# A change to a kernel

A Trainium2 kernel in raw Bass. Each change is traced through the code before it is run; then its result is given, and at the end why.

## The inputs

From the reference program:

~~~python
kernel_name = 'mk_decoder_postln_d2_seqx_r8_857a95'
~~~

The reference program's inputs, by name, type and shape:

~~~text
x: float32 [32, 128, 128]
ctx_1024: float32 [32, 77, 128]
L0_attn_Wp: float32 [128, 256]
L0_attn_bp: float32 [256]
L0_attn_g1: float32 [4, 256]
L0_attn_Whg: float32 [4, 256, 768]
L0_attn_bhg: float32 [4, 768]
L0_attn_Wo: float32 [4, 384, 256]
L0_attn_bo: float32 [4, 256]
L0_attn_g2: float32 [4, 256]
L0_attn_gf: float32 [256]
L0_attn_Wf: float32 [256, 128]
L0_attn_bf: float32 [128]
L0_xattn_Wq: float32 [128, 128]
L0_xattn_bq: float32 [128]
L0_xattn_Wk: float32 [128, 128]
L0_xattn_bk: float32 [128]
L0_xattn_Wv: float32 [128, 128]
L0_xattn_bv: float32 [128]
L0_xattn_Wo: float32 [128, 128]
L0_xattn_bo: float32 [128]
L0_xattn_w1: float32 [64, 3]
L0_xattn_b1: float32 [64]
L0_xattn_w2: float32 [64, 64]
L0_xattn_b2: float32 [64]
L0_xattn_w3: float32 [1, 64]
L0_xattn_b3: float32 [1]
L0_ffn_signatures_raw: float32 [64, 128]
L0_ffn_knot_values: float32 [8]
L0_ffn_temperature: float32 [1]
L0_ffn_compress_w1: float32 [128, 32]
L0_ffn_compress_b1: float32 [32]
L0_ffn_compress_w2: float32 [32, 2]
L0_ffn_compress_b2: float32 [2]
L0_ffn_spline_w1: float32 [64, 2, 16]
L0_ffn_spline_b1: float32 [64, 16]
L0_ffn_spline_w2: float32 [64, 16, 1]
L0_ffn_spline_b2: float32 [64, 1]
L0_ffn_directions: float32 [64, 128]
L0_ffn_norm_gamma: float32 [128]
L0_ffn_norm_beta: float32 [128]
L0_ffn_output_scale: float32 [1]
L1_attn_adaptive_scale: float32 [16]
L1_attn_Wq: float32 [1024, 128]
L1_attn_bq: float32 [1024]
L1_attn_Wk: float32 [1024, 128]
L1_attn_bk: float32 [1024]
L1_attn_Wv: float32 [1024, 128]
L1_attn_bv: float32 [1024]
L1_attn_Wo: float32 [128, 1024]
L1_attn_bo: float32 [128]
L1_attn_gamma: float32 [128]
L1_attn_beta: float32 [128]
L1_xattn_W_Q: float32 [128, 128]
L1_xattn_b_Q: float32 [128]
L1_xattn_W_K: float32 [128, 128]
L1_xattn_b_K: float32 [128]
L1_xattn_W_V: float32 [128, 128]
L1_xattn_b_V: float32 [128]
L1_xattn_W_O: float32 [128, 128]
L1_xattn_b_O: float32 [128]
L1_ffn_w_gate: float32 [128, 8]
L1_ffn_w_expert: float32 [128, 128]
L1_ffn_b_expert: float32 [128]
~~~

## The kernel

This version passes the check below. Parts that the changes do not touch are left out, as marked.

~~~python
from contextlib import ExitStack
import numpy as np
import concourse.bass as bass
from concourse import mybir
F32 = mybir.dt.float32
I32 = mybir.dt.int32
U32 = mybir.dt.uint32
ALU = mybir.AluOpType
ACT = mybir.ActivationFunctionType
AX = mybir.AxisListType
P = 128
B = 32
T = 128
D = 128
NT = B * T
GB = 4
GROUP = GB * T
NG = NT // GROUP
S = 77
# ... lines 20 to 23 left out
class Count:
# ... lines 25 to 27 left out
    def after(self, i, k=1):
        return i * (self.per * self.weight) + (k + self.credits) * self.weight
    def free(self, i, n=0):
# ... lines 31 to 33 left out
class Tools:
# ... lines 35 to 40 left out
    def count(self, name, per=1, weight=1, credits=0):
        c = Count(self.ctx, self.nc, f"{self.tag}_{name}", per, weight, credits)
        self.numbers.append(c.sem.num)
        return c
    def clear_counts(self):
        numbers = sorted(self.numbers)
        with self.nc.Block() as block:
            @block.sync
            def _(sp):
                first = last = numbers[0]
                for n in numbers[1:] + [None]:
                    if n != last + 1:
                        sp.sem_clear(range(first, last + 1))
                        first = n
# ... lines 55 to 60 left out
        "mean": t.sb("mean", [P, P]),
# ... lines 62 to 89 left out
NL = 4
KH = HID // P
KI = DI // P
SIGMOIDS = "sigmoid_and_others"
TP = T + 1
def min_gru(nc, const, xT, x, Wp, bp, g1, Whg, bhg, Wo, bo, g2, gf, Wf, bf):
    with ExitStack() as ctx:
# ... lines 97 to 176 left out
        ORDER = []
        waiting = [("pre_stat", 0, 0, 0, 0)]
        for l in range(NL):
            for u in range(U):
                if u == 0:
                    lag, below = (0, l - 1) if l else (1, NL - 1)
                    nxt, above = 0, l
                else:
                    lag, below = 0, l
# ... lines 186 to 192 left out
                own = [[(kind, of, u, 0, 0) for kind in part] for part in extras]
                mix = [[("mix", lag, other, below, k)] for k in range(KI)]
                ORDER += mix[0] + waiting + mix[1] + mix[2] + [("post_square", lag, other, below, 0)]
# ... lines 196 to 228 left out
        with nc.Block() as block:
            @block.sync
            def _(sp):
# ... lines 232 to 244 left out
                ):
                    sp.dma_start(dst, src, allow_slow_non_contiguous=True).then_inc(loaded[NL].sem, DMA)
                with sp.Fori(0, ITER - 1) as i:
                    for u in range(U):
                        sp.wait_ge(x_turned[u].sem, x_turned[u].after(i))
                        src = x[bass.ds((i + 1) * (U * GB) + u * GB, GB)].rearrange("b t d -> t b d")
                        sp.dma_start(xin[u][:, :, :], src).then_inc(x_loaded[u].sem, DMA)
            @block.tensor
            def _(pe):
# ... lines 254 to 258 left out
                def step(kind, i, u, l, c):
# ... lines 260 to 288 left out
                    elif kind == "gate":
# ... lines 290 to 294 left out
                        pe.wait_ge(ghid_ready.sem, ghid_ready.free(i, n))
# ... lines 296 to 304 left out
                    elif kind == "mix":
                        pe.wait_ge(scan_ready.sem, scan_ready.after(i, chunk_no(u, l, c) + 1))
                        for m in range(KH):
                            if c == 0:
                                pe.wait_ge(out_free.sem, out_free.free(i, out_no(u, l, m)))
# ... lines 310 to 323 left out
                    elif kind == "end_stat2":
# ... lines 325 to 327 left out
                        mm(ps_stat[u][:, :], const["mean"][:, :], sq[u][:, 0, :], start=True, stop=True).then_inc(end_stat[u].sem, 1)
                run(pe, step)
            @block.scalar
            def _(act):
# ... lines 332 to 339 left out
                def inverse(u, i, k, stat, ln, done, bias, scale, shift):
                    act.wait_ge(stat[u].sem, stat[u].after(i, k))
                    f(lnr[u][:, :], ps_stat[u][:, :], ACT.Ln, bias=bias, scale=scale).then_inc(ln[u].sem, 1)
                    act.wait_ge(ln[u].sem, ln[u].after(i, k))
                    f(inv[u][:, :], lnr[u][:, :], ACT.Exp, bias=shift, scale=-0.5).then_inc(done[u].sem, 1)
                rms = (const["tiny"][:, :], RMS_SCALE, const["rms_bias"][:, :])
                def step(kind, i, u, l, c):
# ... lines 347 to 371 left out
                    elif kind == "rec":
# ... lines 373 to 375 left out
                        act.wait_ge(scan_ready.sem, scan_ready.free(i, n))
                        f(zgate[r][:, :], ps_gate[r][:, :], ACT.Sigmoid, bias=bhg_c[:, l, KI + c:KI + c + 1]).then_inc(z_ready.sem, 1)
                        f(sighid[r][:, :], ps_hid[r][:, :], ACT.Sigmoid, bias=bhg_c[:, l, c:c + 1]).then_inc(hid_ready.sem, 1)
# ... lines 379 to 384 left out
                    elif kind in ("load2", "load3"):
# ... lines 386 to 390 left out
                        f(hidden_chunk(u, i, m), ps_stat[u][:, :], ACT.Identity, bias=bp_c[:, m:m + 1]).then_inc(first_ready[u].sem, 1)
                    elif kind == "wf":
                        act.wait_ge(wf_mm[u].sem, wf_mm[u].after(i))
                        f(total[u][:, :], ps_stat[u][:, :], ACT.Identity, bias=bf_c[:, 0:1]).then_inc(total_ready[u].sem, 1)
# ... lines 395 to 408 left out
            def _(pool):
                def step(kind, i, u, l, c):
                    if kind == "rec":
# ... lines 412 to 414 left out
                        pool.wait_ge(scan_ready.sem, scan_ready.free(i, n))
# ... lines 416 to 501 left out
class Norm:
# ... lines 503 to 511 left out
    def mean(self, nc, pe, i, n):
        pe.wait_ge(self.y_ready.sem, self.y_ready.after(i, n + 1))
        nc.tensor.matmul(self.bank[:, :], self.const["mean"][:, :], self.y[:, :], start=True, stop=True).then_inc(self.mean_ready.sem, 1)
    def variance(self, nc, pe, i, n):
        pe.wait_ge(self.sq_ready.sem, self.sq_ready.after(i, n + 1))
        nc.tensor.matmul(self.bank[:, :], self.const["mean"][:, :], self.sq[:, :], start=True, stop=True).then_inc(self.var_ready.sem, 1)
# ... lines 518 to 523 left out
    def inverse(self, nc, act, i, n):
        act.wait_ge(self.var_ready.sem, self.var_ready.after(i, n + 1))
        nc.scalar.activation(self.logs[:, :], self.bank[:, :], ACT.Ln, bias=self.const["eps"][:, :]).then_inc(self.log_ready.sem, 1)
        act.wait_ge(self.log_ready.sem, self.log_ready.after(i, n + 1))
        nc.scalar.activation(self.inv[:, :], self.logs[:, :], ACT.Exp, scale=-0.5).then_inc(self.inv_ready.sem, 1)
# ... lines 529 to 539 left out
def load_transposed(nc, const, tag, pairs, bank):
    with ExitStack() as ctx:
        t = Tools(ctx, nc, tag)
        loads, fills, first = [], [], 0
        for dst, src in pairs:
# ... lines 545 to 554 left out
        with nc.Block() as block:
            def load(engine, which):
                for q in range(which, len(loads), 2):
                    at, n, src = loads[q]
                    if n == 1:
                        engine.dma_start(raw[0:src.shape[0], at, 0:src.shape[1]], src).then_inc(loaded[q].sem, DMA)
# ... lines 561 to 591 left out
def cross_attention(nc, const, tag, xT, context, wq, bq, wk, bk, wv, bv, wo, bo, turn, temper=None):
    with ExitStack() as ctx:
        t = Tools(ctx, nc, tag)
        TILE4 = 4
        ROWS = P // TILE4
        RING = 8 if temper else 2
        VRING = 4 if temper else 2
# ... lines 599 to 601 left out
        bias = {n: t.sb(f"b_{n}", [P, 1]) for n in "qko"}
# ... lines 603 to 608 left out
        kT = [t.sb(f"kT{r}", [P, GB * S]) for r in range(2)]
# ... lines 610 to 624 left out
        ps_s = t.ps("scores", [P, TILE4, 512])
# ... lines 626 to 683 left out
        def place(n, which, read):
# ... lines 685 to 687 left out
            kinds = ("t1", "t2") if at_[0] == "t12" else (at_[0],)
            return [(kind + "_out" * read, n // GB + at_[1], 0) for kind in kinds]
        ORDER = [("bo", 0, 0), ("bo_out", 0, 0)]
        for kind in ("context", "keys", "queries", "values"):
# ... lines 692 to 707 left out
        ORDER = [s for s in ORDER if 0 <= s[1] < (B if s[0] in PER_SEQ else NG)]
        MISC = {}
        for kind, n, _ in ORDER:
# ... lines 711 to 713 left out
        for kind, n, _ in ORDER:
# ... lines 715 to 721 left out
        with nc.Block() as block:
            @block.sync
            def _(sp):
# ... lines 725 to 728 left out
                for dst, src in loads:
                    sp.dma_start(dst, src).then_inc(loaded.sem, DMA)
                if temper:
                    sp.wait_ge(masked.sem, 1 + NPRE)
                    for dst, src in ((w1raw[:, :, :].rearrange("p a b -> p (a b)"), tw1.rearrange("a b -> (a b)").partition_broadcast(P)),
                                     (mb1[0:MLP, :], tb1.rearrange("(p a) -> p a", a=1)), (mb2[0:MLP, :], tb2.rearrange("(p a) -> p a", a=1)),
                                     (w3raw[0:MLP, :], tw3.rearrange("a p -> p a")), (mb3[:, :], tb3.partition_broadcast(P))):
                        sp.dma_start(dst, src, allow_slow_non_contiguous=True).then_inc(loaded.sem, DMA)
# ... lines 737 to 779 left out
        with nc.Block() as block:
# ... lines 781 to 787 left out
            def _(pe):
# ... lines 789 to 793 left out
                for kind, n, c in ORDER:
                    if kind == "bo":
                        mm(ps_m[:, 0:1], const["mean"][:, :], bias["o"][:, :], start=True, stop=True).then_inc(misc_mm.sem, 1)
# ... lines 797 to 866 left out
                    elif kind == "var":
                        misc(kind, n)
                        pe.wait_ge(sq_ready.sem, n + 1)
                        mm(ps_m[:, :], const["mean"][:, :], sq[:, :], start=True, stop=True).then_inc(misc_mm.sem, 1)
            @block.scalar
            def _(act):
# ... lines 873 to 876 left out
                for kind, n, c in ORDER:
# ... lines 878 to 882 left out
                    elif kind == "keys_out":
# ... lines 884 to 888 left out
                        f(kT[n % 2][:, :], ps_m[:, 0:GB * S], ACT.Identity, bias=bias["k"][:, :]).then_inc(misc_free.sem, 1)
                    elif kind == "queries_out":
# ... lines 891 to 895 left out
                        f(q[n % 2][:, :], ps_m[:, :], ACT.Identity, bias=bias["q"][:, :]).then_inc(misc_free.sem, 1)
                    elif kind == "soft":
# ... lines 898 to 900 left out
                        f(e1[n % 2][:, :, :], dist[:, n % RING, :, :], ACT.Exp, scale=DK ** -0.5).then_inc(e1_ready.sem, 1)
                    elif kind == "t1_out":
                        misc("t1", n)
                        f(g1[:, :], ps_m[:, 0:GB * H], ACT.Gelu, bias=mb1[:, :]).then_inc(g1_ready.sem, 1)
                        act.wait_ge(g1_ready.sem, n + 1)
                        act.sem_inc(misc_free.sem, 1)
                    elif kind == "t2_out":
                        misc("t2", n)
                        f(g2[:, :], ps_m[:, 0:GB * H], ACT.Gelu, bias=mb2[:, :]).then_inc(g2_ready.sem, 1)
# ... lines 910 to 912 left out
                    elif kind == "rate":
# ... lines 914 to 916 left out
                        f(rt[:, :], lt[:, :], ACT.Exp, bias=half[:, :], scale=-1.0).then_inc(rt_ready.sem, 1)
                    elif kind == "exp":
# ... lines 919 to 921 left out
                        else:
# ... lines 923 to 925 left out
                            f(probs[n % 2][:, :, :], dist[:, n % RING, :, :], ACT.Exp, scale=DK ** -0.5).then_inc(p_ready.sem, 1)
# ... lines 927 to 931 left out
                    elif kind == "logs" and n % 2:
# ... lines 933 to 935 left out
                        f(logz[:, :], ps_a[:, 2 * T:], ACT.Ln, bias=const["tiny"][:, :]).then_inc(logz_ready.sem, 1)
                        act.wait_ge(logz_ready.sem, n // 2 + 1)
                        f(rz[:, :], logz[:, :], ACT.Exp, scale=-1.0).then_inc(rz_ready.sem, 1)
# ... lines 939 to 941 left out
                    elif kind == "var_out":
                        misc("var", n)
                        f(logs[:, :], ps_m[:, :], ACT.Ln, bias=const["eps"][:, :]).then_inc(logs_ready.sem, 1)
                        act.wait_ge(logs_ready.sem, n + 1)
                        act.sem_inc(misc_free.sem, 1)
                        f(inv[:, :], logs[:, :], ACT.Exp, scale=-0.5).then_inc(inv_ready.sem, 1)
            @block.gpsimd
            def _(pool):
                for kind, n, c in ORDER:
# ... lines 951 to 977 left out
                    elif kind == "feat":
                        pool.wait_ge(z_ready.sem, n + 1)
                        pool.tensor_tensor(s2[:, :, :], s2[:, :, :], z1[:, :, :], ALU.mult).then_inc(small.sem, 1)
                        pool.wait_ge(small.sem, small_after["first", n])
# ... lines 982 to 987 left out
            def _(dve):
# ... lines 989 to 993 left out
                for kind, n, c in ORDER:
                    if kind == "bo_out":
                        misc("bo", n)
                        v.tensor_tensor(bias["o"][:, :], bias["o"][:, :], ps_m[:, 0:1], ALU.subtract).then_inc(misc_free.sem, 1)
                    elif kind == "values_out":
# ... lines 999 to 1001 left out
                        place = vpad[:, n % VRING, :, :, :].rearrange("p b h c -> p (b h c)").rearrange("p (x c) -> p x c", c=TILE4 * ROWS)
# ... lines 1003 to 1007 left out
                    elif kind == "scores":
# ... lines 1009 to 1014 left out
                        top = m[:, n, :].rearrange("p (r i) -> p r i", i=TILE4)
                        v.tensor_reduce(top, scored(), AX.X, ALU.max).then_inc(m_ready.sem, 1)
                        dve.wait_ge(m_ready.sem, n + 1)
                        v.tensor_tensor(dist[:, n % RING, :, :].rearrange("p (r i) s -> p r i s", i=TILE4), scored(),
                                        top.unsqueeze(3).broadcast_to([P, TILE4, TILE4, S]), ALU.subtract).then_inc(d_ready.sem, 1)
# ... lines 1020 to 1031 left out
                    elif kind == "mean":
# ... lines 1033 to 1036 left out
                        v.tensor_reduce(ks[:, :], kT[n % 2][:, :].rearrange("p (b s) -> p b s", b=GB), AX.X, ALU.add).then_inc(qks_ready.sem, 1)
# ... lines 1038 to 1048 left out
                    elif kind == "scale" and n % 2:
                        dve.wait_ge(rz_ready.sem, n // 2 + 1)
                        if n >= 2 * GB:
                            dve.wait_ge(misc_mm.sem, MISC["mix", n // GB - 2] + 1)
                        at = n // 2 % 2 * 2 * T
                        v.tensor_tensor(oT[n // GB % 2][:, at:at + 2 * T], ps_a[:, 0:2 * T], rz[:, :], ALU.mult).then_inc(o_ready.sem, 1)
                    elif kind == "mix_out":
# ... lines 1056 to 1058 left out
                        v.scalar_tensor_tensor(y[:, :], ps_m[:, :], bias["o"][:, 0:1], group(n), ALU.add, ALU.add).then_inc(y_ready.sem, 1)
# ... lines 1060 to 1065 left out
class DoubleNorm:
    def __init__(self, t, const, name, per, y, sq, logs, inv, bank, gamma, beta, y_credits=0):
        self.own = Norm(t, const, f"{name}_own", per, y, sq, logs, inv, bank, y_credits)
# ... lines 1069 to 1080 left out
    def gain(self, nc, dve, i, n, x):
        y = self.own.y[:, :]
        dve.wait_ge(self.own.inv_ready.sem, self.own.inv_ready.after(i, n + 1))
        nc.vector.scalar_tensor_tensor(y, y, self.gamma[:, 0:1], self.own.inv[:, :], ALU.mult, ALU.mult).then_inc(self.gained.sem, 1)
# ... lines 1085 to 1107 left out
def tile_ffn(nc, const, xT, raw, knots, temp, cw1, cb1, cw2, cb2, sw1, sb1, sw2, sb2, dirs, gamma, beta, scale):
    with ExitStack() as ctx:
# ... lines 1110 to 1112 left out
        NS = CLUSTERS + TILES
# ... lines 1114 to 1129 left out
        scale_c = t.sb("scale", [P, 1])
# ... lines 1131 to 1133 left out
        scores = t.sb("scores", [P, B, NS])
# ... lines 1135 to 1143 left out
        top = t.sb("top", [P, B])
# ... lines 1145 to 1173 left out
        with nc.Block() as block:
            @block.sync
            def _(sp):
# ... lines 1177 to 1183 left out
                for dst, src in loads:
                    sp.dma_start(dst, src).then_inc(loaded.sem, DMA)
# ... lines 1186 to 1213 left out
        with nc.Block() as block:
            @block.tensor
            def _(pe):
                mm = nc.tensor.matmul
                with pe.Fori(0, ITER) as i:
                    for u in range(U):
                        pe.wait_ge(xs_ready.sem, xs_ready.after(i, u + 1))
                        pe.wait_ge(sc_kept.sem, sc_kept.free(i, u))
# ... lines 1222 to 1224 left out
                        pe.wait_ge(hid_ready.sem, hid_ready.free(i, u))
                        mm(ps_b[u][0:COMP, :], w1[:, :], xs[u][:, :], start=True, stop=True).then_inc(hid_mm.sem, 1)
                    for u in range(U):
                        pe.wait_ge(hid_ready.sem, hid_ready.after(i, u + 1))
                        pe.wait_ge(comp_kept.sem, comp_kept.free(i, u))
# ... lines 1230 to 1233 left out
            def _(act):
                f = nc.scalar.activation
                with act.Fori(0, ITER) as i:
                    for u in range(U):
                        act.wait_ge(hid_ready.sem, hid_ready.free(i, u))
                        f(xs[u][:, :], group_of(xT, i, u, U), ACT.Copy).then_inc(xs_ready.sem, 1)
                    for u in range(U):
                        act.wait_ge(hid_mm.sem, hid_mm.after(i, u + 1))
                        act.wait_ge(comp_kept.sem, comp_kept.free(i, u))
                        f(hid[u][:, :], ps_b[u][0:COMP, :], ACT.Gelu, bias=b1[:, :]).then_inc(hid_ready.sem, 1)
            @block.vector
            def _(dve):
                v = nc.vector
                with dve.Fori(0, ITER) as i:
                    for u in range(U):
                        first = i * (U * GB) + u * GB
                        dve.wait_ge(sc_mm.sem, sc_mm.after(i, u + 1))
                        v.tensor_copy(scores[:, bass.ds(first, GB), :], ps_a[u][:, 0:GB * NS].rearrange("p (b n) -> p b n", b=GB)).then_inc(sc_kept.sem, 1)
                    for u in range(U):
                        first = i * (U * GB) + u * GB
# ... lines 1254 to 1258 left out
        with nc.Block() as block:
            @block.scalar
            def _(act):
# ... lines 1262 to 1264 left out
                f(e3, scores[:, :, 0:CLUSTERS], ACT.Exp, scale=nit[:, :]).then_inc(exp_ready.sem, 1)
                act.wait_ge(exp_asked.sem, 1)
                f(e3, mine[:, :, :], ACT.Exp, scale=nit[:, :]).then_inc(exp_ready.sem, 1)
# ... lines 1268 to 1307 left out
        norm = [DoubleNorm(t, const, f"ln{u}", 1, y[u], sq[u], logs[u], inv[u], ps_n[u], gamma_c, beta_c, y_credits=1)
                for u in range(U)]
        ORDER = []
# ... lines 1311 to 1324 left out
        with nc.Block() as block:
            @block.tensor
            def _(pe):
                mm, turn = nc.tensor.matmul, nc.tensor.transpose
                def step(kind, i, u):
                    if kind == "turn":
                        pe.wait_ge(oh_ready.sem, oh_ready.after(i, u + 1))
                        pe.wait_ge(norm[u].own.y_ready.sem, norm[u].own.y_ready.free(i))
# ... lines 1333 to 1340 left out
                    elif kind == "turn_weighed":
                        pe.wait_ge(ohm_ready.sem, ohm_ready.after(i, u + 1))
                        for b in range(GB):
                            last = turn(ps_c[u][:, b * T:(b + 1) * T], ohm[u][:, b, :], const["ident"][:, :])
# ... lines 1345 to 1348 left out
                    elif kind == "own_mean":
                        pe.wait_ge(norm[u].stream.log_ready.sem, norm[u].stream.log_ready.free(i))
                        norm[u].own.mean(nc, pe, i, 0)
                    elif kind == "own_variance":
                        norm[u].own.variance(nc, pe, i, 0)
                    elif kind == "mean":
                        norm[u].stream.mean(nc, pe, i, 0)
                    elif kind == "variance":
                        norm[u].stream.variance(nc, pe, i, 0)
                run(pe, step)
            @block.scalar
            def _(act):
                f = nc.scalar.activation
                nc.scalar.preload_act_table_set(LN_EXP)
                def step(kind, i, u):
                    if kind == "turn":
# ... lines 1365 to 1369 left out
                    elif kind == "own_square":
                        norm[u].own.square(nc, act, i, 0)
                    elif kind == "own_inverse":
                        norm[u].own.inverse(nc, act, i, 0)
                    elif kind == "square":
                        norm[u].stream.square(nc, act, i, 0)
                    elif kind == "inverse":
                        norm[u].stream.inverse(nc, act, i, 0)
                run(act, step)
            @block.vector
            def _(dve):
                v = nc.vector
                for u in range(U):
                    norm[u].give(dve)
                    xT_ready[u].give(dve)
                    norm[u].own.y_ready.give(dve)
                def step(kind, i, u):
                    first = i * (U * GB) + u * GB
                    if kind == "one_hot":
                        shape = [P, GB, CLUSTERS, TPC]
                        v.tensor_tensor(oh[u][:, :, 0:TILES].rearrange("p b (c j) -> p b c j", c=CLUSTERS),
                                        cluster[:, bass.ds(first, GB), :].unsqueeze(3).broadcast_to(shape),
                                        local[:, bass.ds(first, GB), :].unsqueeze(2).broadcast_to(shape), ALU.mult).then_inc(oh_ready.sem, 1)
                    elif kind == "weigh":
# ... lines 1394 to 1400 left out
                        c = lambda n: comp[:, bass.ds(first, GB), n:n + 1].broadcast_to([P, GB, GRID])
# ... lines 1402 to 1411 left out
                    elif kind == "sum":
                        dve.wait_ge(dir_mm.sem, dir_mm.after(i, u + 1))
                        dve.wait_ge(xT_ready[u].sem, xT_ready[u].free(i))
                        v.tensor_tensor(y[u][:, :], ps_a[u][:, :], group_of(xT, i, u, U), ALU.add).then_inc(norm[u].own.y_ready.sem, 1)
                    elif kind == "own_mean":
                        norm[u].own.centre(nc, dve, i, 0)
                    elif kind == "gain":
                        norm[u].gain(nc, dve, i, 0, group_of(xT, i, u, U))
                    elif kind == "mean":
                        norm[u].stream.centre(nc, dve, i, 0)
                    elif kind == "divide":
                        norm[u].stream.divide(nc, dve, i, 0, group_of(xT, i, u, U), xT_ready[u])
# ... lines 1424 to 1426 left out
INNER = H * HD
PAIRS = H // 2
HALF = 4
def self_attention(nc, const, xT, scale, wq, bq, wk, bk, wv, bv, wo, bo, gamma, beta):
    with ExitStack() as ctx:
        t = Tools(ctx, nc, "self")
        STEPS = GB * 2
        LAST = NG * STEPS
        w = {n: t.sb(f"w_{n}", [P, INNER]) for n in "qkvo"}
        bq_c, bk_c, bv_c, sc_c = (t.sb(n, [P, PAIRS]) for n in ("bq", "bk", "bv", "scale"))
        bo_c, gamma_c, beta_c = (t.sb(n, [P, 1]) for n in ("bo", "gamma", "beta"))
        mid = t.sb("mid", [P, PAIRS])
        ps_s = [t.ps(f"scores{r}", [P, 2, 512]) for r in range(2)]
# ... lines 1440 to 1442 left out
        qT = [t.sb(f"qT{r}", [P, PAIRS, GROUP]) for r in range(2)]
        kT = [t.sb(f"kT{r}", [P, PAIRS, GROUP]) for r in range(2)]
        vs = [t.sb(f"v{r}", [P, INNER]) for r in range(2)]
# ... lines 1446 to 1457 left out
        with nc.Block() as block:
            @block.sync
            def _(sp):
                cols = lambda a: a.rearrange("(n p) -> p n", p=P)
                loads = [(bq_c[:, :], cols(bq)), (bk_c[:, :], cols(bk)), (bv_c[:, :], cols(bv)), (bo_c[:, :], cols(bo)),
                         (gamma_c[:, :], cols(gamma)), (beta_c[:, :], cols(beta)),
                         (sc_c[0:HD, :], scale.rearrange("(c a) -> a c", a=2)[0:1, :].broadcast_to([HD, PAIRS])),
                         (sc_c[HD:P, :], scale.rearrange("(c a) -> a c", a=2)[1:2, :].broadcast_to([HD, PAIRS]))]
                for dst, src in loads:
                    sp.dma_start(dst, src, allow_slow_non_contiguous=True).then_inc(loaded.sem, DMA)
            @block.tensor
            def _(pe):
                pe.wait_ge(loaded.sem, 8 * DMA)
                nc.tensor.matmul(bank[0][:, 0:1], const["mean"][:, :], bo_c[:, :], start=True, stop=True).then_inc(bias_mm.sem, 1)
# ... lines 1472 to 1476 left out
            def _(dve):
# ... lines 1478 to 1484 left out
                nc.vector.tensor_scalar(sc_c[:, :], sc_c[:, :], HD ** -0.5, None, ALU.mult).then_inc(scaled.sem, 1)
                dve.wait_ge(scaled.sem, 3)
                nc.vector.tensor_tensor(bq_c[:, :], bq_c[:, :], sc_c[:, :], ALU.mult)
                dve.wait_ge(bias_mm.sem, 2)
                nc.vector.tensor_tensor(bo_c[:, :], bo_c[:, :], bank[0][:, 0:1], ALU.subtract).then_inc(scaled.sem, 1)
                dve.wait_ge(scaled.sem, 4)
                nc.vector.tensor_tensor(bo_c[:, :], bo_c[:, :], bank[1][:, 0:1], ALU.add)
        turned = [t.count(f"turned{e}") for e in range(2)]
        pt_ready = [t.count(f"pt_ready{e}") for e in range(2)]
        s_mm = t.count("s_mm")
        neg_ready = t.count("neg_ready")
        p_ready = t.count("p_ready")
        rz_ready = t.count("rz_ready")
        pn_ready = t.count("pn_ready")
        filled = [t.count(f"filled{r}") for r in range(2)]
        freed = [t.count(f"freed{r}") for r in range(2)]
        sq_ready = t.count("sq_ready")
        inv_ready = t.count("inv_ready")
# ... lines 1503 to 1544 stand in the diff
                TURN[op] = len(TURN)
        def shared(engine, op):
            source = (op[0][:-4],) + op[1:]
            r = TURN[source] % 2
            engine.wait_ge(filled[r].sem, TURN[source] // 2 + 1)
            return bank[r], freed[r].sem
        def taken(engine, *ops):
            for r in range(2):
                counts = [TURN[op] // 2 + 1 for op in ops if TURN[op] % 2 == r]
                if counts:
                    engine.wait_ge(freed[r].sem, max(counts))
        def group(g):
            return xT[:, g * GROUP:(g + 1) * GROUP]
        def seq(g, b):
            return xT[:, g * GROUP + b * T:g * GROUP + (b + 1) * T]
        with nc.Block() as block:
            @block.tensor
            def _(pe):
                mm, turn = nc.tensor.matmul, nc.tensor.transpose
                ident = const["ident"]
                for op in ORDER:
# ... lines 1566 to 1571 left out
                    if kind == "proj":
# ... lines 1573 to 1575 left out
                    elif kind == "val":
                        last = mm(to[:, :], seq(n, a), w["v"][:, j * 512:(j + 1) * 512], start=True, stop=True)
                        last.then_inc(filled[r].sem, 1)
                    elif kind == "scores":
# ... lines 1580 to 1582 left out
                        taken(pe, *[("proj", g, 2 * half * HALF + i, 0) for i in range(2 * HALF)])
                        for jj in range(HALF):
                            c = half * HALF + jj
                            for e in range(2):
                                rows = slice(e * HD, (e + 1) * HD)
                                last = mm(ps_s[n % 2][:, e, jj * T:(jj + 1) * T], qT[g % 2][rows, c, b * T:(b + 1) * T],
                                          kT[g % 2][rows, c, b * T:(b + 1) * T], start=True, stop=True)
                        last.then_inc(s_mm.sem, 1)
                    elif kind == "turn":
# ... lines 1592 to 1594 left out
                        for jj in range(HALF):
                            last = turn(ps_t[a][:, jj * T:(jj + 1) * T], probs[n % 2][:, a, jj, :], ident[:, :])
                        last.then_inc(turned[a].sem, 1)
                    elif kind == "attend":
                        for e in range(2):
                            pe.wait_ge(pt_ready[e].sem, n + 1)
                        taken(pe, *[("val", n // STEPS, n % STEPS // 2, i) for i in range(2)])
                        for jj in range(HALF):
                            for e in range(2):
                                head = 2 * (n % 2 * HALF + jj) + e
                                last = mm(to[e * HD:(e + 1) * HD, jj * T:(jj + 1) * T], vs[n // 2 % 2][:, head * HD:(head + 1) * HD],
                                          pt[n % 2][:, e, jj, :], start=True, stop=True)
                        last.then_inc(filled[r].sem, 1)
                    elif kind == "mix":
                        s = n * GB + a
                        taken(pe, ("attend", 2 * s, 0, 0), ("attend", 2 * s + 1, 0, 0))
                        for c in range(PAIRS):
                            last = mm(to[:, 0:T], w["o"][:, c * P:(c + 1) * P], oT[s % 2][:, c, :], start=(c == 0), stop=(c == PAIRS - 1))
                        last.then_inc(filled[r].sem, 1)
                    elif kind in ("own", "var"):
                        pe.wait_ge(sq_ready.sem, 2 * n + (1 if kind == "own" else 2))
                        mm(to[:, :], const["mean"][:, :], sq[:, :], start=True, stop=True).then_inc(filled[r].sem, 1)
                    elif kind == "mean":
                        pe.wait_ge(sum_ready.sem, n + 1)
                        mm(to[:, :], const["mean"][:, :], y[n % 2][:, :], start=True, stop=True).then_inc(filled[r].sem, 1)
            @block.scalar
            def _(act):
                f = nc.scalar.activation
                nc.scalar.preload_act_table_set(LN_EXP)
                def square(g, which):
# ... lines 1625 to 1636 stand in the diff
                        if a == 0:
                            act.wait_ge(neg_ready.sem, n + 1)
                            if n >= 2:
                                act.wait_ge(rz_ready.sem, n - 1)
                        if n >= 2:
                            act.wait_ge(turned[a].sem, n - 1)
                        for jj in range(HALF):
                            last = f(probs[n % 2][:, a, jj, :], ps_s[n % 2][:, a, jj * T:(jj + 1) * T], ACT.Exp,
                                     bias=neg[n % 2][:, a, jj:jj + 1], accum_out=z[n % 2][:, a, jj:jj + 1])
                        last.then_inc(p_ready.sem, 1)
                    elif kind == "mix_out" and a == GB - 1:
                        taken(act, *[("mix", n, i, 0) for i in range(GB)])
                        square(n, 0)
                    elif kind == "mean_out":
                        taken(act, ("mean", n, 0, 0))
                        square(n, 1)
                    elif kind in ("own_out", "var_out"):
                        src, free = shared(act, op)
                        f(logs[:, :], src[:, :], ACT.Ln, bias=const["eps"][:, :]).then_inc(free, 1)
                        taken(act, (kind[:-4], n, 0, 0))
                        if kind == "var_out":
                            act.wait_ge(sum_ready.sem, n + 1)
                        elif n:
                            act.wait_ge(xT_ready.sem, n)
                        f(inv[:, :], logs[:, :], ACT.Exp, scale=-0.5).then_inc(inv_ready.sem, 1)
            @block.gpsimd
            def _(pool):
                for kind, n, a, j in ORDER:
                    if kind == "norm":
                        pool.wait_ge(rz_ready.sem, n + 1)
                        whole = rz[n % 2][:, :, :].unsqueeze(3).broadcast_to([P, 2, HALF, T])
                        pool.tensor_tensor(probs[n % 2][:, :, :, :], probs[n % 2][:, :, :, :], whole, ALU.mult).then_inc(pn_ready.sem, 1)
            @block.vector
            def _(dve):
# ... lines 1671 to 1681 stand in the diff
                            dve.wait_ge(p_ready.sem, 2 * (n - 1))
                        v.tensor_reduce(neg[n % 2][:, :, :], ps_s[n % 2][:, :, :].rearrange("p e (j t) -> p e j t", t=T), AX.X, ALU.max, negate=True).then_inc(neg_ready.sem, 1)
                    elif kind == "norm":
                        dve.wait_ge(p_ready.sem, 2 * (n + 1))
                        if n >= 2:
                            dve.wait_ge(pn_ready.sem, n - 1)
                        v.reciprocal(rz[n % 2][:, :, :], z[n % 2][:, :, :]).then_inc(rz_ready.sem, 1)
                    elif kind == "turn":
                        if n >= 2 and a == 0:
                            r, at = TURN["attend", n - 2, 0, 0] % 2, TURN["attend", n - 2, 0, 0] // 2
                            dve.wait_ge(filled[r].sem, at + 1)
                        dve.wait_ge(turned[a].sem, n + 1)
                        v.tensor_copy(pt[n % 2][:, a, :, :].rearrange("p j t -> p (j t)"), ps_t[a][:, :]).then_inc(pt_ready[a].sem, 1)
                    elif kind == "attend_out":
                        src, free = shared(dve, op)
                        v.tensor_copy(oT[n // 2 % 2][:, n % 2 * HALF:(n % 2 + 1) * HALF, :].rearrange("p j t -> p (j t)"), src[:, :]).then_inc(free, 1)
                    elif kind == "mix_out":
                        src, free = shared(dve, op)
                        v.scalar_tensor_tensor(y[n % 2][:, a * T:(a + 1) * T], src[:, 0:T], bo_c[:, 0:1], seq(n, a), ALU.add, ALU.add).then_inc(free, 1)
                    elif kind == "own_out":
                        out = y[n % 2][:, :]
                        taken(dve, *[("mix", n, i, 0) for i in range(GB)])
# ... lines 1704 to 1707 left out
                    elif kind == "mean_out":
                        src, free = shared(dve, op)
                        dve.wait_ge(sum_ready.sem, n + 1)
                        v.tensor_tensor(y[n % 2][:, :], y[n % 2][:, :], src[:, :], ALU.subtract).then_inc(free, 1)
                    elif kind == "var_out":
                        dve.wait_ge(inv_ready.sem, 2 * n + 2)
                        taken(dve, ("mean", n, 0, 0))
                        v.tensor_tensor(group(n), y[n % 2][:, :], inv[:, :], ALU.mult).then_inc(xT_ready.sem, 1)
        t.clear_counts()
EXPERTS, CAPACITY = 8, 100
def moe_ffn(nc, const, xT, w_gate, w_expert, b_expert, out):
    with ExitStack() as ctx:
        t = Tools(ctx, nc, "moe")
        U = 2
        ITER = NG // U
# ... lines 1723 to 1734 left out
        top = t.sb("top", [P, B])
# ... lines 1736 to 1739 left out
        before = t.sb("before", [P, EXPERTS, B])
        place = t.sb("place", [P, B, EXPERTS])
# ... lines 1742 to 1759 left out
        with nc.Block() as block:
            @block.sync
            def _(sp):
                for dst, src in ((wg[:, :], w_gate), (we[:, :], w_expert), (be_row[:, :], b_expert.partition_broadcast(P))):
                    sp.dma_start(dst, src).then_inc(loaded.sem, DMA)
# ... lines 1765 to 1780 left out
        with nc.Block() as block:
            @block.tensor
            def _(pe):
                mm, turn = nc.tensor.matmul, nc.tensor.transpose
                with pe.Fori(0, ITER) as i:
                    for u in range(U):
                        tok = lambda b: xs[u][:, b * T:(b + 1) * T]
                        pe.wait_ge(xs_ready.sem, xs_ready.after(i, u + 1))
                        pe.wait_ge(g_kept.sem, g_kept.free(i, u))
# ... lines 1790 to 1792 left out
                        pe.wait_ge(e_kept.sem, e_kept.free(i, u))
# ... lines 1794 to 1796 left out
                        pe.wait_ge(x_kept.sem, x_kept.free(i, u))
                        for b in range(GB):
                            last = turn(ps_x[u][:, b * D:(b + 1) * D], tok(b), const["ident"][:, :])
                        last.then_inc(x_mm.sem, 1)
            @block.scalar
            def _(act):
                f = nc.scalar.activation
                with act.Fori(0, ITER) as i:
                    for u in range(U):
                        act.wait_ge(x_mm.sem, x_mm.free(i, u))
                        f(xs[u][:, :], group_of(xT, i, u, U), ACT.Copy).then_inc(xs_ready.sem, 1)
                    for u in range(U):
                        first = i * (U * GB) + u * GB
                        act.wait_ge(x_mm.sem, x_mm.after(i, u + 1))
                        f(xtok[:, bass.ds(first, GB), :], ps_x[u][:, :].rearrange("p (b d) -> p b d", d=D), ACT.Copy).then_inc(x_kept.sem, 1)
            @block.vector
            def _(dve):
                v = nc.vector
                with dve.Fori(0, ITER) as i:
                    for u in range(U):
                        first = i * (U * GB) + u * GB
                        dve.wait_ge(g_mm.sem, g_mm.after(i, u + 1))
                        v.tensor_copy(logits[:, bass.ds(first, GB), :], ps_g[u][:, 0:GB * EXPERTS].rearrange("p (b n) -> p b n", b=GB)).then_inc(g_kept.sem, 1)
                        dve.wait_ge(e_mm.sem, e_mm.after(i, u + 1))
                        v.tensor_tensor(expert[:, bass.ds(first, GB), :], ps_e[u][:, :].rearrange("p (b d) -> p b d", d=D),
# ... lines 1822 to 1826 left out
        with nc.Block() as block:
# ... lines 1828 to 1838 left out
            def _(dve):
# ... lines 1840 to 1843 left out
                link(v.tensor_reduce(top[:, :], logits[:, :, :], AX.X, ALU.max))
                v.tensor_tensor(probs[:, :, :], logits[:, :, :], wide(top), ALU.subtract).then_inc(dist_ready.sem, 1)
# ... lines 1846 to 1869 left out
        with nc.Block() as block:
# ... lines 1871 to 1880 left out
            def _(act):
                f = nc.scalar.activation
                with act.Fori(0, ITER) as i:
                    for u in range(U):
                        nc.scalar.preload_act_table_set("natural_log_exp_and_others")
                        act.wait_ge(mv_ready.sem, mv_ready.after(i, u + 1))
                        f(logs[u][:, :], mv[u][:, :, 1:2].rearrange("p b a -> p (b a)"), ACT.Ln, bias=const["eps"][:, :]).then_inc(log_ready.sem, 1)
                        act.wait_ge(log_ready.sem, log_ready.after(i, u + 1))
                        f(inv[u][:, :], logs[u][:, :], ACT.Exp, scale=-0.5).then_inc(inv_ready.sem, 1)
            @block.vector
            def _(dve):
# ... lines 1892 to 1895 left out
                with dve.Fori(0, ITER) as i:
                    for u in range(U):
                        first = i * (U * GB) + u * GB
                        dve.wait_ge(res_ready.sem, res_ready.free(i, u))
                        v.tensor_tensor(yt[u][:, :, :], expert[:, bass.ds(first, GB), :],
                                        gate[:, bass.ds(first, GB)].unsqueeze(2).broadcast_to([P, GB, D]), ALU.mult).then_inc(part.sem, 1)
                        dve.wait_ge(part.sem, part.after(i, u + 1))
                        v.tensor_tensor(yt[u][:, :, :], yt[u][:, :, :], xtok[:, bass.ds(first, GB), :], ALU.add).then_inc(y_ready.sem, 1)
# ... lines 1904 to 1912 left out
                    for u in range(U):
                        dve.wait_ge(inv_ready.sem, inv_ready.after(i, u + 1))
                        dve.wait_ge(stored[u].sem, stored[u].free(i))
# ... lines 1916 to 1947 left out
~~~

## The check

Each version is built for the chip and then run in the instruction-level simulator with its race detector on. The run must end, and the outputs must be finite and agree with the reference within bounds. A version can fail by a data race, a semaphore race, a deadlock, NaN or inf, wrong values, a read of memory that it has not written, or a refusal by the build. The simulator fills memory that was never written with NaN and refuses most reads of bytes that still belong to an earlier tile.

## Change 1, to the kernel above

~~~diff
--- before.py
+++ after.py
@@ -1503,42 +1503,60 @@
         gained = t.count("gained")
         sum_ready = t.count("sum_ready")
         xT_ready = t.count("xT_ready")
-        PROJECT = (2, 2, 2, 2, 2, 3, 3, 0)
+        CARRIED = (("proj", "val", "proj", "mix"), ("own", "proj", "val", "proj"), ("proj", "val", "proj", "mix"),
+                   ("proj", "mean", "val", "proj"), ("proj", "val", "proj", "mix"), ("var", "proj", "val", "proj", "proj"),
+                   ("proj", "val", "proj", "proj"), ("val", "mix"))
         VALUES = ((0, 1, 0), (0, 1, 1), (0, 2, 0), (0, 2, 1), (0, 3, 0), (0, 3, 1), (1, 0, 0), (1, 0, 1))
         MIX = {0: (-1, 3), 2: (0, 0), 4: (0, 1), 7: (0, 2)}
-        NORM = {1: "own", 3: "mean", 5: "var"}
+        PLACE = {}
         def carried(g, k):
-            first = sum(PROJECT[:k])
-            ops = [("proj", g + 1, n, 0) for n in range(first, first + PROJECT[k])]
-            lag, b, j = VALUES[k]
-            ops[1:1] = [("val", g + lag, b, j)]
-            if k in NORM:
-                ops.insert(1, (NORM[k], g - 1, 0, 0))
-            if k in MIX:
-                ops.append(("mix", g + MIX[k][0], MIX[k][1], 0))
-            return [op for op in ops if 0 <= op[1] < NG]
+            n = sum(kinds.count("proj") for kinds in CARRIED[:k])
+            ops = []
+            for place, kind in enumerate(CARRIED[k]):
+                if kind == "proj":
+                    op, n = ("proj", g + 1, n, 0), n + 1
+                elif kind == "val":
+                    op = ("val", g + VALUES[k][0]) + VALUES[k][1:]
+                elif kind == "mix":
+                    op = ("mix", g + MIX[k][0], MIX[k][1], 0)
+                else:
+                    op = (kind, g - 1, 0, 0)
+                PLACE[op] = place
+                ops.append(op)
+            return ops
         def read(op):
             return (op[0] + "_out",) + op[1:]
+        def by_scalar(op):
+            return PLACE[op] % 2 == 0
         ORDER = []
         for n in range(2 * PAIRS):
-            ORDER += [("proj", 0, n, 0), read(("proj", 0, n, 0))]
+            op = ("proj", 0, n, 0)
+            PLACE[op] = n
+            ORDER += [op, read(op)]
         for j in range(2):
-            ORDER += [("val", 0, 0, j), read(("val", 0, 0, j))]
+            op = ("val", 0, 0, j)
+            PLACE[op] = j
+            ORDER += [op, read(op)]
         for x in range(2):
             ORDER += [("scores", x, 0, 0), ("top", x, 0, 0), ("exp", x, 0, 0), ("exp", x, 1, 0)]
         ORDER += [("norm", 0, 0, 0)]
         for x in range(LAST + STEPS):
             ops = carried(x // STEPS, x % STEPS)
-            own = [("turn", x, 0, 0), ("turn", x, 1, 0), ("norm", x + 1, 0, 0), ("scores", x + 2, 0, 0), ("top", x + 2, 0, 0),
-                   ("exp", x + 2, 0, 0), ("exp", x + 2, 1, 0), ("attend", x, 0, 0), ("attend_out", x, 0, 0)]
-            own = [s for s in own if s[1] < LAST]
-            own_at = {s[0]: s for s in own if s[0] not in ("turn", "exp")}
-            ORDER += [s for s in own if s[0] in ("turn", "norm", "scores")]
-            between = [[s for s in own if s[0] == "top"], [s for s in own if s[0] == "exp" and s[2] == 0], [s for s in own if s[0] == "exp" and s[2] == 1]]
-            for n in range(max(len(ops), 3)):
-                ORDER += [s for op in ops[n:n + 1] for s in (op, read(op))]
-                ORDER += between[n] if n < 3 else []
-            ORDER += [own_at[kind] for kind in ("attend", "attend_out") if kind in own_at]
+            now, later = x < LAST, x + 2 < LAST
+            if now:
+                ORDER += [("turn", x, 0, 0), ("turn", x, 1, 0)]
+            if x + 1 < LAST:
+                ORDER += [("norm", x + 1, 0, 0)]
+            if later:
+                ORDER += [("scores", x + 2, 0, 0)]
+            behind = (("top", 0), ("exp", 0), ("exp", 1))
+            for n, op in enumerate(ops):
+                if 0 <= op[1] < NG:
+                    ORDER += [op, read(op)]
+                if later and n < len(behind):
+                    ORDER += [(behind[n][0], x + 2, behind[n][1], 0)]
+            if now:
+                ORDER += [("attend", x, 0, 0), ("attend_out", x, 0, 0)]
         TURN = {}
         for op in ORDER:
             if op[0] in ("proj", "val", "mix", "own", "mean", "var", "attend"):
@@ -1625,12 +1643,16 @@
                     f(sq[:, :], y[g % 2][:, :], ACT.Square).then_inc(sq_ready.sem, 1)
                 for op in ORDER:
                     kind, n, a, j = op
-                    if kind == "proj_out" and a % 2 == 0:
+                    if kind == "proj_out" and by_scalar(("proj", n, a, j)):
                         src, free = shared(act, op)
+                        c = a // 2
                         if n >= 2:
                             act.wait_ge(s_mm.sem, (n - 1) * STEPS)
-                        f(qT[n % 2][:, a // 2, :], src[:, :], ACT.Identity, bias=bq_c[:, a // 2:a // 2 + 1], scale=sc_c[:, a // 2:a // 2 + 1]).then_inc(free, 1)
-                    elif kind == "val_out":
+                        if a % 2 == 0:
+                            f(qT[n % 2][:, c, :], src[:, :], ACT.Identity, bias=bq_c[:, c:c + 1], scale=sc_c[:, c:c + 1]).then_inc(free, 1)
+                        else:
+                            f(kT[n % 2][:, c, :], src[:, :], ACT.Identity, bias=bk_c[:, c:c + 1]).then_inc(free, 1)
+                    elif kind == "val_out" and by_scalar(("val", n, a, j)):
                         src, free = shared(act, op)
                         f(vs[(n * GB + a) % 2][:, j * 512:(j + 1) * 512], src[:, :], ACT.Copy).then_inc(free, 1)
                     elif kind == "exp":
@@ -1671,11 +1693,18 @@
                 v = nc.vector
                 for op in ORDER:
                     kind, n, a, j = op
-                    if kind == "proj_out" and a % 2:
+                    if kind == "proj_out" and not by_scalar(("proj", n, a, j)):
                         src, free = shared(dve, op)
+                        c = a // 2
                         if n >= 2:
                             dve.wait_ge(s_mm.sem, (n - 1) * STEPS)
-                        v.tensor_scalar(kT[n % 2][:, a // 2, :], src[:, :], bk_c[:, a // 2:a // 2 + 1], None, ALU.add).then_inc(free, 1)
+                        if a % 2 == 0:
+                            v.tensor_scalar(qT[n % 2][:, c, :], src[:, :], sc_c[:, c:c + 1], bq_c[:, c:c + 1], ALU.mult, ALU.add).then_inc(free, 1)
+                        else:
+                            v.tensor_scalar(kT[n % 2][:, c, :], src[:, :], bk_c[:, c:c + 1], None, ALU.add).then_inc(free, 1)
+                    elif kind == "val_out" and not by_scalar(("val", n, a, j)):
+                        src, free = shared(dve, op)
+                        v.tensor_copy(vs[(n * GB + a) % 2][:, j * 512:(j + 1) * 512], src[:, :]).then_inc(free, 1)
                     elif kind == "top":
                         dve.wait_ge(s_mm.sem, n + 1)
                         if n >= 2:
~~~

### Trace

1. The diff, hunk by hunk.
- Schedule builder: `PROJECT` and `NORM` become `CARRIED`, a table of kinds per step. `PLACE` and `by_scalar` give each op a parity. The `ORDER` loop is rewritten; `between` over `range(max(len(ops), 3))` becomes `behind` inside `enumerate(ops)`.
- Scalar engine: `proj_out` and `val_out` run only where `by_scalar` holds; a kT branch is added. Touches `qT`, `kT`, `vs`, `bank[r]`, `freed[r]`.
- Vector engine: the complement, with a qT `tensor_scalar` and a `tensor_copy` into `vs`. Same buffers and semaphores.

2. Does the table still carry every projection in time? The "proj" entries per step are 2, 2, 2, 2, 2, 3, 3, 0, with running totals 2, 4, 6, 8, 10, 13, 16, 16. `("scores", x + 2, ...)` at step 6 of a group needs projections 0 to 7 of the next group, and at step 7 needs 8 to 15, by `taken(pe, *[("proj", g, 2 * half * HALF + i, 0) ...])`. The totals before steps 6 and 7 are 13 and 16. Enough, so the waits for the projections are met in order.

3. Does each reader get exactly one engine? `PLACE[op] = place` is set for each op in `carried`, and the prologue sets it for `("proj", 0, n, 0)` and `("val", 0, 0, j)`. The values with lag 1 at steps 6 and 7 supply `("val", g + 1, 0, j)`, so no key in `ORDER` is missing. Ops with a group outside 0..NG-1 are filtered by `if 0 <= op[1] < NG`. The two branches test `by_scalar` and its negation, so each bank read increments `freed[r]` once.

4. Are the new vector operands sound? `v.tensor_scalar(qT..., src, sc_c, bq_c, ALU.mult, ALU.add)` has one PSUM tensor input and two [P, 1] scalars. All values are F32 here as far as the lines show, and the Trainium skill's page on VectorE asks only that two such scalars share a dtype. The value is src times scale plus bias, the same as the Identity activation with `scale=sc_c` and `bias=bq_c`. `bq_c` was already multiplied by `sc_c` in an earlier block. Nothing differs numerically beyond rounding.

5. Can `vs` be overwritten by the vector engine while an attend still reads it? At step x = 8g the value op writes sequence 4g+1 into slot 1, last read by attends x-2 and x-1. Those attends precede the value matmul on the PE. The page on TensorE says matmuls start and complete in program order, so `filled[r]` of the value matmul implies the attends are done. `shared(dve, op)` waits on that count, which closes it for either engine.

6. Can the q and k writes by a second engine meet old scores? Both branches keep `if n >= 2: ...wait_ge(s_mm.sem, (n - 1) * STEPS)`. For n = 2 that is 8, meaning all scores of group 0, the last user of slot 0. Closed.

7. Is the norm chain still ordered? "own" moves to place 0 of step 1, just after `mix` of `(g - 1, 3)` in step 0. The square is issued by the scalar engine at that `mix_out`, ahead of `own_out`. "mean" sits in step 3 and "var" in step 5, in the right sequence. Closed.

8. Is every `top` and `exp` still issued? `behind` has three entries: `("top", 0)`, `("exp", 0)`, `("exp", 1)`. They are appended only inside `for n, op in enumerate(ops)`, under `n < len(behind)`, so a step needs at least three ops to issue all three. `carried` returns an unfiltered list, so its length is that of `CARRIED[k]`: 4, 4, 4, 4, 4, 5, 4, and for k = 7 only 2, since the last entry is `("val", "mix")`. The loop there runs n = 0 and n = 1 only.
- x = 0: four ops, so `top` 2, `exp` 2 half 0 and `exp` 2 half 1 are issued.
- x = 7: n = 0 issues val then `("top", 9, 0, 0)`; n = 1 issues mix then `("exp", 9, 0, 0)`. `("exp", 9, 1, 0)` is never appended.
- x = 15, 23 and so on to 55 drop exp 17, 25 and on to 57; at x = 63 `later` is false.
The removed line covered this with `range(max(len(ops), 3))`. The prologue issues exps only for x = 0 and 1, so no other line supplies it.

9. What does the missing exp do to `p_ready`? Each exp op ends with `last.then_inc(p_ready.sem, 1)`. Steps 0 to 8 contribute 18, and `exp` 9 half 0 makes 19. At x = 8 the schedule issues `("norm", 9, 0, 0)`. The vector engine's branch has `dve.wait_ge(p_ready.sem, 2 * (n + 1))`, which is 20. The value stands at 19.

10. Can a later exp supply the twentieth count and turn this into wrong values rather than a stop? The next exp on the scalar engine is `("exp", 10, 0, 0)`, with a == 0, so it executes `act.wait_ge(neg_ready.sem, n + 1)`, which is 11. The eleventh `neg_ready` increment comes from `("top", 10, 0, 0)` on the vector engine. In `ORDER` norm 9 is placed before scores 10 and top 10, so top 10 lies behind the blocked wait in the same instruction stream. The same exp also waits `rz_ready` for n - 1 = 9, which norms 0 to 8 satisfy. So the vector engine waits for `p_ready` 20, the scalar engine waits for `neg_ready` 11, and neither can advance.

11. Could something fail before that? In steps 0 to 7 every exp that is needed is present. Norm 8, issued at x = 7, needs `p_ready` 18, which exps 0 to 8 give. The mixed increments on `freed[r]` come from two engines, but each follows a `filled[r]` wait; the lines where the PE waits before refilling a bank are left out. Nothing printed shows a race earlier.

12. Weighing: operands, buffer reuse and projection counts close. The one fault is the step of two ops, which loses half of one exp per group. It is met with certainty at step 8 of the self attention, on any schedule, and it leaves two engines waiting on each other for ever. The forecast is a hang.

Verdict before the run: it deadlocks (chance of passing: 2 in 100).

### Result

The version deadlocked.

~~~text
DeadlockException: Deadlock detected!
simulate(): machine quiescent with 17 timeline(s) still parked — deadlock:
  core 0 I-12581: parked on SemWait { wait: SyncWait { sync_type: semaphore, id: 125, ant_name: Some("self_neg_ready"), wait_mode: sem_ge_imm, wait_value: Some(11), wait_reg: None }, receive_overhead_ns: 4 }
  core 0 I-13567: parked on SemWait { wait: SyncWait { sync_type: semaphore, id: 123, ant_name: Some("self_rz_ready"), wait_mode: sem_ge_imm, wait_value: Some(10), wait_reg: None }, receive_overhead_ns: 35 }
  core 0 I-13835: parked on SemWait { wait: SyncWait { sync_type: semaphore, id: 124, ant_name: Some("self_p_ready"), wait_mode: sem_ge_imm, wait_value: Some(20), wait_reg: None }, receive_overhead_ns: 11 }
[cut]
~~~

## Trying a fix

Steps 8 to 10 found it: the missing `("exp", 9, 1, 0)` leaves `self_p_ready` short of 20 and the scalar engine at `self_neg_ready` 11. `self_rz_ready` 10 is the Pool's norm 9. The message is cut. `behind[len(ops):]` must be issued before the attend.

~~~diff
--- before.py
+++ after.py
@@ -1556,4 +1556,6 @@
                 if later and n < len(behind):
                     ORDER += [(behind[n][0], x + 2, behind[n][1], 0)]
+            if later:
+                ORDER += [(name, x + 2, half, 0) for name, half in behind[len(ops):]]
             if now:
                 ORDER += [("attend", x, 0, 0), ("attend_out", x, 0, 0)]
~~~

At x = 7 the slice holds the one missing `("exp", 1)`; for every other step it is empty, so no exp is issued twice and norm 9 finds 20 counts. The late exp stands after mix and before the attend, and its waits refer to earlier ops. The remaining risk is a race in the shared use of `freed[r]` or the moved `own`, hidden by the stop. Both appear ordered by the bank waits, though part of that rests on left-out lines. Chance of passing: 92 in 100.

The patched version passed the check.

The pass confirms that issuing the rest of `behind` cures the stop; it was not run on a chip. Nothing of the change is given up.

The forecast's "for every other step it is empty" is false: the slice also supplies a half at x = 15, 23 and so on to 55, seven in all with x = 7. "must be issued before the attend" is too strong: the scalar engine has no printed attend branch. Bank refills rested partly on left-out lines.

## Why change 1 failed

The case turns on a rule of the code: each norm counts two exp increments for every step up to its own, so the schedule has to issue both halves whatever the length of `CARRIED[k]`. Before the change, `range(max(len(ops), 3))` protected the steps that carry two ops.

The Trainium skill's page on debugging hangs names an unsatisfiable set of semaphore waits as a cause, so a chip would hang too (not run).

The trace in hindsight. Step 8 decided it by counting the two ops of the last table entry against three `behind` entries; steps 9 and 10 derived the waits of the vector and scalar engines. One slip: step 12 says the fault "loses half of one exp per group". By step 8's own list (x = 7, 15 to 55) seven halves are dropped in eight groups, since x = 63 has `later` false.

The pass of the patched version settles, for the simulator, the doubts closed in steps 2 to 7 and step 11's doubt about bank refills, which rested on left-out lines. It does not settle them for the chip.

To carry over. When a schedule builder that interleaves two lists is rewritten, compare the loop's trip count with both lists at the shortest entry, and count the increments that each later wait needs.
